# A change to a kernel

A Trainium2 kernel in raw Bass. Each change is traced through the code before it is run; then its result is given, and at the end why.

## The inputs

From the reference program:

~~~python
kernel_name = 'mk_adj_ffn_d4_adj_r2_1bdf22'
~~~

The reference program's inputs, by name, type and shape:

~~~text
x: float32 [16, 512, 128]
adj: int32 [16, 512, 512]
nodemask: float32 [16, 512]
L0_gnn_W: float32 [128, 128]
L0_gnn_a: float32 [256, 1]
L0_ffn_W_in: float32 [128, 644]
L0_ffn_conv_w: float32 [384, 4]
L0_ffn_conv_b: float32 [384]
L0_ffn_dt_bias: float32 [4]
L0_ffn_A_log: float32 [4]
L0_ffn_D: float32 [4]
L0_ffn_norm_w: float32 [256]
L0_ffn_W_out: float32 [256, 128]
L0_ffn_W_lin: float32 [128, 128]
L0_ffn_b_lin: float32 [128]
L1_gnn_W: float32 [128, 128]
L1_gnn_a: float32 [256, 1]
L1_ffn_router_w: float32 [8, 128]
L1_ffn_w1: float32 [8, 128, 128]
L1_ffn_b1: float32 [8, 128]
L1_ffn_w2: float32 [8, 128, 128]
L1_ffn_b2: float32 [8, 128]
L2_gnn_W: float32 [128, 128]
L2_gnn_a: float32 [256, 1]
L2_ffn_Wg: float32 [128, 8]
L2_ffn_bg: float32 [8]
L2_ffn_W1: float32 [8, 128, 512]
L2_ffn_b1: float32 [8, 512]
L2_ffn_W2: float32 [8, 512, 128]
L2_ffn_b2: float32 [8, 128]
L3_gnn_W: float32 [128, 128]
L3_gnn_b: float32 [128]
L3_gnn_a: float32 [4, 64]
L3_ffn_Wr: float32 [128, 8]
L3_ffn_br: float32 [8]
L3_ffn_ln_g: float32 [8, 128]
L3_ffn_ln_b: float32 [8, 128]
L3_ffn_W1: float32 [8, 128, 512]
L3_ffn_b1: float32 [8, 512]
L3_ffn_W2: float32 [8, 512, 128]
L3_ffn_b2: float32 [8, 128]
~~~

## The kernel

This version passes the check below. Parts that the changes do not touch are left out, as marked.

~~~python
import numpy as np
import concourse.bass as bass
from concourse import mybir
from contextlib import ExitStack
F32 = mybir.dt.float32
F32R = mybir.dt.float32r
BF16 = mybir.dt.bfloat16
I32 = mybir.dt.int32
U32 = mybir.dt.uint32
ALU = mybir.AluOpType
ACT = mybir.ActivationFunctionType
AX = mybir.AxisListType
B, N, D = 16, 512, 128
P = 128
R = N // P
PAIRS = B // 2
E = 8
LN_EPS = 1e-5
SLOPE = 0.2
MASKED = -float(2 ** 53)
def pairs(eng, body):
    body(0)
    with eng.Fori(1, PAIRS - 1) as pair:
        body(pair)
    body(PAIRS - 1)
def wait(eng, sem, value):
    if isinstance(value, int) and value <= 0:
        return
    eng.wait_ge(sem, value)
def layer_semaphores(nc, ctx, name):
# ... lines 31 to 34 left out
    def sem(n):
        made.append(nc.alloc_semaphore(name=f"{name}_{n}"))
        return made[-1]
    ctx.callback(clear)
    return sem
def alone(eng, passed):
    eng.sem_inc(passed, 1)
class Chain:
    def __init__(self, eng, sem, per_pair):
        self.eng, self.sem, self.per_pair = eng, sem, per_pair
        self.base, self.count, self.before = 0, 0, 0
    def pair(self, pair):
        self.base, self.count = pair * self.per_pair + self.before, 0
    def end_pair(self):
        assert self.count == self.per_pair, f"chain {self.count}"
    def link(self, ins):
        self.count += 1
        ins.then_inc(self.sem, 1)
# ... lines 53 to 61 stand in the diff
            return ctx.enter_context(nc.sbuf_tensor(f"{name}_{n}", shape, dt))
# ... lines 63 to 118 stand in the diff
            if load:
                x_in, adj, nm = load
                x_v = x_in.rearrange("b (r p) d -> p (b r) d", p=P)
                adj_v = adj.rearrange("b (r p) j -> p (b r) j", p=P)
# ... lines 123 to 129 stand in the diff
                    sp.dma_start(bias_row[:, r, :], bias.partition_broadcast(P)).then_inc(w_loaded, 16)
            if load:
                sp.dma_start(nm_sb[:, :], nm).then_inc(w_loaded, 16)
                def load_adj(pair, half):
# ... lines 134 to 147 stand in the diff
                        load_adj(pair, half)
                for half in range(2):
                    store_mask(PAIRS - 1, half)
# ... lines 151 to 198 stand in the diff
                act.wait_ge(xT_ready, 2 * pair + half + 1)
                nc.scalar.copy(xT[:, half, :], ps_xT[:, :]).then_inc(xT_copied, 1)
# ... lines 201 to 260 stand in the diff
                if load:
                    dve.wait_ge(x_loaded[0], 16)
                    if not (isinstance(pair, int) and pair == 0):
# ... lines 264 to 485 stand in the diff
    NG = E * HC
    LAG = 2
    LATE = LAG + 1
    unit = NG // 8
    S_TRANSPOSE, S_LOGITS, S_TOP, S_TANH, S_COMBINE_W, S_COMB_T, S_COMB_SPLIT = [unit * k for k in range(7)]
    S_OUT = LATE + 2
    S_UPDATE = S_OUT + 1
    S_STATS, S_NORM, S_NORM2 = unit + 1, 5 * unit, 7 * unit
    Hs = F32R if split_h else F32
    HR = 2 if split_h else 4
    ctx = ExitStack()
    with ctx:
        def sb(n, shape, dt=F32):
            return ctx.enter_context(nc.sbuf_tensor(f"{name}_{n}", shape, dt))
        def pb(n):
            return ctx.enter_context(nc.psum_tensor(f"{name}_{n}", [P, 512], F32))
        sem = layer_semaphores(nc, ctx, name)
# ... lines 503 to 511 left out
        with ExitStack() as setup:
            def ssb(n, shape, dt=F32):
                return setup.enter_context(nc.sbuf_tensor(f"{name}_{n}", shape, dt))
# ... lines 515 to 519 left out
            small_loaded, staged = sem("small_loaded"), [sem("staged0"), sem("staged1")]
            split_done, scaled, bias_mm, zeroed, w2_high = [sem(n) for n in ("w_split", "scaled", "bias_mm", "zeroed", "w2_high")]
            with nc.Block() as block:
# ... lines 523 to 528 left out
                def _(sp):
                    for dst, src in small:
                        sp.dma_start(dst, src).then_inc(small_loaded, 16)
                    for e in range(E):
                        wait(sp, split_done, 2 * e - 1)
                        sp.dma_start(stage[:, 0, :], w1[e]).then_inc(staged[0], 16)
                        wait(sp, split_done, 2 * e)
# ... lines 536 to 543 left out
                def _(dve):
# ... lines 545 to 548 left out
                    for e in range(E):
# ... lines 550 to 561 left out
                        if split_h:
                            nc.vector.tensor_copy(w2v, stage[:, 1, :]).then_inc(w2_high, 1)
                            dve.wait_ge(w2_high, e + 1)
                            nc.vector.tensor_tensor(w2l[:, e, :, :].rearrange("p c d -> p (c d)"), stage[:, 1, :],
                                                    w2v.bitcast(F32), ALU.subtract).then_inc(split_done, 1)
# ... lines 567 to 581 left out
        stats, aggr, rstd = sb("stats", [P, 2, R, 6]), sb("aggr", [P, 2, R, 2]), sb("rstd", [P, 2, R])
        xn = sb("xn", [P, 2, R, P])
        xT = sb("xT", [P, N])
# ... lines 585 to 604 left out
        ps_w, ps_xT, ps_small, ps_out = pb("ps_w"), pb("ps_xT"), pb("ps_small"), pb("ps_out")
        stats_ready, rstd_ready, xn_ready = sem("stats_ready"), sem("rstd_ready"), sem("xn_ready")
        stats2_ready, rstd2_ready, xn2_ready = sem("stats2_ready"), sem("rstd2_ready"), sem("xn2_ready")
        xT_ready, xT_copied = sem("xT_ready"), sem("xT_copied")
# ... lines 609 to 612 left out
        out_ready, x_done = sem("out_ready"), sem("x_done")
        dve_chain, pool_chain = sem("dve_chain"), sem("pool_chain")
        def steps(pair, half):
            first = isinstance(pair, int) and pair == 0 and half == 0
# ... lines 617 to 626 left out
            def rstd_of(pair, half):
                b = 2 * pair + half
                pool.wait_ge(stats_ready, b + 1)
                chain.link(nc.gpsimd.tensor_tensor(rstd[:, half, :], aggr[:, half, :, 1], env["eps"][:, :], ALU.add))
                nc.gpsimd.tensor_tensor(rstd[:, half, :], rstd[:, half, :], env["minus_half"][:, :], ALU.pow)\
                  .then_inc(rstd_ready, 1)
# ... lines 633 to 641 left out
                chain.link(nc.gpsimd.tensor_tensor(rstd2[:, :], aggr2[:, :, 1], env["eps"][:, :], ALU.add))
# ... lines 643 to 745 left out
            def normalize(pair, half):
                b = 2 * pair + half
                dve.wait_ge(rstd_ready, b + 1)
                wait(dve, xT_ready, b - 1)
                for r in range(R):
                    ins = nc.vector.tensor_scalar(xn[:, half, r, :], X[:, bass.ds(b * N + r * D, D)],
                                                  aggr[:, half, r, 0:1], rstd[:, half, r:r + 1], ALU.subtract, ALU.mult)
                ins.then_inc(xn_ready, 1)
# ... lines 754 to 979 left out
def mamba_layer(nc, env, name, w_in, conv_w, conv_b, dt_bias, a_log, d_skip, norm_w, w_out_t, w_lin, b_lin):
    X, ident = env["X"], env["ident"]
    INNER, STATE, HEADS, HEAD, TAPS = 256, 64, 4, 64, 4
# ... lines 983 to 985 left out
    PAD = 4
    RH = R * HEADS
    ctx = ExitStack()
    with ctx:
        def sb(n, shape, dt=F32):
            return ctx.enter_context(nc.sbuf_tensor(f"{name}_{n}", shape, dt))
        def pb(n):
            return ctx.enter_context(nc.psum_tensor(f"{name}_{n}", [P, 512], F32))
        sem = layer_semaphores(nc, ctx, name)
# ... lines 995 to 1010 left out
            zeros = ssb("zeros", [P, PAD])
# ... lines 1012 to 1066 left out
        stats, aggr, rstd = sb("stats", [P, 2, R, 6]), sb("aggr", [P, 2, R, 2]), sb("rstd", [P, 2, R])
        xn = sb("xn", [P, 2, R, P])
        xT = sb("xT", [P, N])
# ... lines 1070 to 1076 left out
        rest, exp_rest = sb("rest", [P, RH]), sb("exp_rest", [P, RH])
# ... lines 1078 to 1090 left out
        ps_bc, ps_c1, ps_c2, ps_s, ps_small, ps_c3 = [pb(n) for n in ("ps_bc", "ps_c1", "ps_c2", "ps_s", "ps_small", "ps_c3")]
# ... lines 1092 to 1102 left out
            def body(pair):
                for half in range(2):
                    first = isinstance(pair, int) and pair == 0 and half == 0
                    last = isinstance(pair, int) and pair == PAIRS - 1 and half == 1
                    nxt = (pair, 1) if half == 0 else (pair + 1, 0)
                    for r in range(R):
                        body_of(pair, half, r, first, last, nxt)
# ... lines 1110 to 1113 left out
            def rstd_of(pair, half):
                b = 2 * pair + half
                pool.wait_ge(stats_ready, b + 1)
                chain.link(nc.gpsimd.tensor_tensor(rstd[:, half, :], aggr[:, half, :, 1], env["eps"][:, :], ALU.add))
                nc.gpsimd.tensor_tensor(rstd[:, half, :], rstd[:, half, :], env["minus_half"][:, :], ALU.pow)\
                  .then_inc(rstd_ready, 1)
# ... lines 1120 to 1152 left out
            def body(pair):
                chain.pair(pair)
                inner(pair)
                if not (isinstance(pair, int) and pair == PAIRS - 1):
                    chain.end_pair()
# ... lines 1158 to 1160 left out
            def copy_xT(b):
                act.wait_ge(f_ready, b * FU + 1)
                wait(act, x_split, b)
                wait(act, f_ready, (b - 1) * FU + FU)
                nc.scalar.copy(xT[:, :], ps_f[0][:, :]).then_inc(f_read, 1)
# ... lines 1166 to 1401 left out
            def body(pair):
                chain.pair(pair)
                inner(pair)
                if not (isinstance(pair, int) and pair == PAIRS - 1):
                    chain.end_pair()
# ... lines 1407 to 1410 left out
        def _(pe):
# ... lines 1412 to 1506 left out
            def step(pair, half, r, first, last, nxt):
# ... lines 1508 to 1526 left out
def build(nc, a, out, layers=range(8), only_load=None):
    ctx = ExitStack()
    with ctx:
        X = ctx.enter_context(nc.sbuf_tensor("X", [P, B * N], F32))
        ident = ctx.enter_context(nc.sbuf_tensor("ident", [P, P], F32))
        minus_half = ctx.enter_context(nc.sbuf_tensor("minus_half", [P, R], F32))
        ident_zero, ident_done = (ctx.enter_context(nc.semaphore(n)) for n in ("ident_zero", "ident_done"))
        dve_passed, pool_passed = (ctx.enter_context(nc.semaphore(n)) for n in ("dve_passed", "pool_passed"))
        out_stored = ctx.enter_context(nc.semaphore("out_stored"))
        mask_dram = nc.dram_tensor("mask_dram", [B, P, R * N], BF16, kind="Internal").ap()
        eps = ctx.enter_context(nc.sbuf_tensor("eps", [P, R], F32))
        env = {"X": X, "ident": ident, "minus_half": minus_half, "eps": eps, "mask_dram": mask_dram,
               "dve_passed": dve_passed, "pool_passed": pool_passed}
        with nc.Block() as block:
            @block.gpsimd
            def _(pool):
                nc.gpsimd.memset(minus_half[:, :], -0.5)
                nc.gpsimd.memset(eps[:, :], LN_EPS)
                nc.gpsimd.memset(ident[:, :], 0.0).then_inc(ident_zero, 1)
# ... lines 1546 to 1551 left out
        else:
            gnn_layer(nc, env, "g0", a["L0_gnn_W"], a["L0_gnn_Wt"], a["L0_gnn_A"], 1, elu=True,
                      node_mask=True, load=(a["x"], a["adj"], a["nodemask"]))
# ... lines 1555 to 1574 left out
        with nc.Block() as block:
            @block.sync
            def _(sp):
                out_v = out.rearrange("b (r p) d -> p (b r) d", p=P)
                sp.dma_start(out_v, X[:, :].rearrange("p (t d) -> p t d", d=D)).then_inc(out_stored, 16)
                sp.wait_ge(out_stored, 16)
def _layout(inputs):
    arrays = {k: np.ascontiguousarray(v) for k, v in inputs.items()}
    arrays["nodemask"] = np.ascontiguousarray(inputs["nodemask"].reshape(B * R, P).T)
    for l in range(4):
        w, a = arrays.pop(f"L{l}_gnn_W"), arrays.pop(f"L{l}_gnn_a")
        if l >= 2:
            w = w.T
# ... lines 1588 to 1597 stand in the diff
    arrays["L0_ffn_conv_w"] = np.ascontiguousarray(arrays["L0_ffn_conv_w"].T)
    arrays["L0_ffn_W_out_t"] = np.ascontiguousarray(arrays.pop("L0_ffn_W_out").T)
    arrays["L1_ffn_router_w"] = np.ascontiguousarray(arrays["L1_ffn_router_w"].T)
    for l in (1, 2, 3):
        name = f"L{l}_ffn_b1"
        arrays[name] = np.ascontiguousarray(arrays[name].reshape(-1, P).T)
        arrays[f"L{l}_ffn_b2"] = np.ascontiguousarray(arrays[f"L{l}_ffn_b2"].T)
    for name in ("L3_ffn_ln_g", "L3_ffn_ln_b"):
        arrays[name] = np.ascontiguousarray(arrays[name].T)
# ... lines 1607 to 1618 left out
~~~

## The check

Each version is built for the chip and then run in the instruction-level simulator with its race detector on. The run must end, and the outputs must be finite and agree with the reference within bounds. A version can fail by a data race, a semaphore race, a deadlock, NaN or inf, wrong values, a read of memory that it has not written, or a refusal by the build. The simulator fills memory that was never written with NaN and refuses most reads of bytes that still belong to an earlier tile.

## Change 1, to the kernel above

~~~diff
--- before.py
+++ after.py
@@ -53,9 +53,15 @@
         self.eng.wait_ge(self.sem, self.base + self.count)
     def end_prologue(self):
         self.before, self.count = self.count, 0
-def gnn_layer(nc, env, name, w, wt, a_cols, heads, elu=False, node_mask=None, bias=None, load=None):
+def gnn_layer(nc, env, name, w, wt, a_pad, heads, elu=False, node_mask=None, bias=None, load=None):
     X, ident, mask_dram = env["X"], env["ident"], env["mask_dram"]
     C = D // heads
+    T = heads * R
+    Z_AT, LEAKY_AT, COPY_AT, ATTEND_AT = 5, 4, -1, -2
+    STATS_AT, NORM_AT, XT_AT, ROWS_AT, SPLIT_AT, SIDES_AT, WH_AT = 12, 11, 10, 9, 8, 7, 2
+    MASK_AT = 7
+    FINISH_AT, ELU_AT, UPDATE_AT = -(T + 2), -(T + 3), -(T + 4)
+    TAIL = T + 4
     ctx = ExitStack()
     with ctx:
         def sb(n, shape, dt=F32):
@@ -63,56 +69,70 @@
         def pb(n):
             return ctx.enter_context(nc.psum_tensor(f"{name}_{n}", [P, 512], F32))
         sem = layer_semaphores(nc, ctx, name)
-        w_sb, wt_sb, a_sb = sb("w", [P, D]), sb("wt", [P, D]), sb("a", [P, 2 * heads])
-        wa = sb("wa", [P, 2 * heads])
-        wt_bc = sb("wt_bc", [P, heads, P])
-        stats, aggr = sb("stats", [P, 2, R, 6]), sb("aggr", [P, 2, R, 2])
-        rstd = sb("rstd", [P, 2, R])
+        w_sb, wt_sb, a_sb = sb("w", [P, D]), sb("wt", [P, D]), sb("a", [P, P])
+        wa = sb("wa", [P, P])
+        st_const = sb("st_const", [P, 1])
+        row_lo, row_hi = sb("row_lo", [P, 1]), sb("row_hi", [P, 1])
+        head_lo, head_hi = sb("head_lo", [P, heads]), sb("head_hi", [P, heads])
+        stats, aggr, rstd = sb("stats", [P, 2, R, 6]), sb("aggr", [P, 2, R, 2]), sb("rstd", [P, 2, R])
         xn = sb("xn", [P, 2, R, P])
         xT = sb("xT", [P, 2, N])
         wh = sb("wh", [P, 2, R, D])
-        s_col = sb("s_col", [P, 2, R, heads])
-        tm = sb("tm", [P, 2, R, N])
-        tmax = sb("tmax", [P, 2, R])
-        z_max, top = sb("z_max", [P, R]), sb("top", [P, R])
-        c1, c2 = sb("c1", [P, 2, R]), sb("c2", [P, 2, R])
-        e1, e2 = sb("e1", [P, 2, N]), sb("e2", [P, 2, N])
-        prob = sb("prob", [P, 2, N])
-        probT = sb("probT", [P, 2, R, P])
-        rowsum = sb("rowsum", [P, 2, R, heads])
-        rinv = sb("rinv", [P, R, heads])
+        rows = sb("rows", [P, N], F32R)
+        lhs, rhs = sb("lhs", [P, 2, heads, N], F32R), sb("rhs", [P, 2, N], F32R)
+        score = sb("score", [P, 2, R, N])
+        z_max, z_low, neg_top = sb("z_max", [P, 2, R]), sb("z_low", [P, R]), sb("neg_top", [P, 2, R])
+        prob, probT = sb("prob", [P, R, N]), sb("probT", [P, R, R, P])
+        rowsum, rinv = sb("rowsum", [P, 2, R, heads]), sb("rinv", [P, R, heads])
         att = sb("att", [P, 2, N])
         neg, eneg = sb("neg", [P, N]), sb("eneg", [P, N])
+        mask = sb("mask", [P, 2, R * N], BF16)
         if bias is not None:
-            bias_col = sb("bias_col", [P, 1])
-            bias_lhs = sb("bias_lhs", [P, P])
-            bias_row = sb("bias_row", [P, R, D])
-            st_const = sb("st_const", [P, 2 * heads])
-            s_const = sb("s_const", [P, heads])
-        mask = sb("mask", [P, 2, R * N], BF16)
+            bias_col, bias_row = sb("bias_col", [P, 1]), sb("bias_row", [P, R, D])
         if load:
-            adj_in = sb("adj_in", [P, 2, R, N], I32)
-            nm_sb = sb("nm", [P, B * R])
-        ps_xT, ps_wh, ps_s, ps_out = pb("ps_xT"), pb("ps_wh"), pb("ps_s"), pb("ps_out")
-        ps_t = [pb(f"ps_t{i}") for i in range(2)]
+            adj_in, nm_sb = sb("adj_in", [P, 2, R, N], I32), sb("nm", [P, B * R])
+        ps_xT, ps_wh = pb("ps_xT"), pb("ps_wh")
+        ps_out = [pb(f"ps_out{i}") for i in range(2)]
+        ps_z = [pb(f"ps_z{i}") for i in range(2)]
         ps_pT = [pb(f"ps_pT{i}") for i in range(2)]
-        w_loaded, wa_done, wa_copied, setup_done = sem("w_loaded"), sem("wa_done"), sem("wa_copied"), sem("setup_done")
+        w_loaded, wa_done, wa_copied, consts = [sem(n) for n in ("w_loaded", "wa_done", "wa_copied", "consts")]
         stats_ready, rstd_ready, xn_ready = sem("stats_ready"), sem("rstd_ready"), sem("xn_ready")
-        xT_ready, xT_copied = sem("xT_ready"), sem("xT_copied")
-        wh_ready, wh_copied = sem("wh_ready"), sem("wh_copied")
-        t_ready, bias_ready, exps_ready = sem("t_ready"), sem("bias_ready"), sem("exps_ready")
-        prob_ready, pT_ready, pT_copied = sem("prob_ready"), sem("pT_ready"), sem("pT_copied")
-        out_done, out_used, neg_ready, eneg_ready = sem("out_done"), sem("out_used"), sem("neg_ready"), sem("eneg_ready")
-        att_ready, x_done = sem("att_ready"), sem("x_done")
+        xT_ready, xT_copied, wh_ready, wh_copied = [sem(n) for n in ("xT_ready", "xT_copied", "wh_ready", "wh_copied")]
+        rows_ready, rows_split, sides_ready = sem("rows_ready"), sem("rows_split"), sem("sides_ready")
+        z_ready, scored, leaky_done, top_ready = sem("z_ready"), sem("scored"), sem("leaky_done"), sem("top_ready")
+        prob_ready, pT_ready, pT_copied, out_done = [sem(n) for n in ("prob_ready", "pT_ready", "pT_copied", "out_done")]
+        out_used, neg_ready, eneg_ready, att_ready, x_done = [
+            sem(n) for n in ("out_used", "neg_ready", "eneg_ready", "att_ready", "x_done")]
         dve_chain, pool_chain = sem("dve_chain"), sem("pool_chain")
         if load:
-            x_loaded = [sem("x_loaded0"), sem("x_loaded1")]
-            adj_loaded = [sem("adj_loaded0"), sem("adj_loaded1")]
-            mask_done = sem("mask_done")
-            mask_stored = [sem("mask_stored0"), sem("mask_stored1")]
+            x_loaded, adj_loaded = [sem("x_loaded0"), sem("x_loaded1")], [sem("adj_loaded0"), sem("adj_loaded1")]
+            mask_done, mask_stored = sem("mask_done"), [sem("mask_stored0"), sem("mask_stored1")]
         else:
             mask_loaded = [sem("mask_loaded0"), sem("mask_loaded1")]
-            half_free = sem("half_free")
+        def tile_at(pair, half, k, ahead):
+            turn, rest = divmod(half * T + k + ahead, 2 * T)
+            if isinstance(pair, int) and not 0 <= pair + turn < PAIRS:
+                return None
+            return pair + turn, rest // T, rest % T // R, rest % R
+        def graph_at(pair, half, k, ahead):
+            t = tile_at(pair, half, k, ahead)
+            return t[:2] if t and t[2:] == (0, 0) else None
+        def tile_number(pair, half, h, r):
+            return (2 * pair + half) * T + h * R + r
+        def walk(eng, step):
+            before = -(-STATS_AT // T)
+            for k in range(-before * T, 0):
+                step(0, 0, k)
+            for k in range(2 * T):
+                step(0, k // T, k % T)
+            with eng.Fori(1, PAIRS - 2) as pair:
+                for k in range(2 * T):
+                    step(pair, k // T, k % T)
+            for pair in (PAIRS - 2, PAIRS - 1):
+                for k in range(2 * T):
+                    step(pair, k // T, k % T)
+            for k in range(TAIL - T + 1):
+                step(PAIRS, 0, k)
         block = ctx.enter_context(nc.Block())
         @block.sync
         def _(sp):
@@ -123,7 +143,7 @@
                 sp.dma_start(X[:, 0:2 * N].rearrange("p (t d) -> p t d", d=D), x_v[:, 0:2 * R, :]).then_inc(x_loaded[0], 16)
             sp.dma_start(w_sb[:, :], w).then_inc(w_loaded, 16)
             sp.dma_start(wt_sb[:, :], wt).then_inc(w_loaded, 16)
-            sp.dma_start(a_sb[:, :], a_cols).then_inc(w_loaded, 16)
+            sp.dma_start(a_sb[:, :], a_pad).then_inc(w_loaded, 16)
             if bias is not None:
                 sp.dma_start(bias_col[:, :], bias.rearrange("(p o) -> p o", o=1)).then_inc(w_loaded, 16)
                 for r in range(R):
@@ -134,14 +154,14 @@
                     wait(sp, mask_done, 2 * pair + half - 1)
                     sp.dma_start(adj_in[:, half, :, :], adj_v[:, bass.ds((2 * pair + half) * R, R), :])\
                       .then_inc(adj_loaded[half], 16)
-                load_adj(0, 0)
-                load_adj(0, 1)
-                sp.dma_start(X[:, 2 * N:B * N].rearrange("p (t d) -> p t d", d=D), x_v[:, 2 * R:, :]).then_inc(x_loaded[1], 16)
                 def store_mask(pair, half):
                     b = 2 * pair + half
                     sp.wait_ge(mask_done, b + 1)
                     sp.dma_start(mask_dram[bass.ds(b, 1)].rearrange("b p n -> p (b n)"), mask[:, half, :])\
                       .then_inc(mask_stored[half], 16)
+                load_adj(0, 0)
+                load_adj(0, 1)
+                sp.dma_start(X[:, 2 * N:B * N].rearrange("p (t d) -> p t d", d=D), x_v[:, 2 * R:, :]).then_inc(x_loaded[1], 16)
                 with sp.Fori(1, PAIRS) as pair:
                     for half in range(2):
                         store_mask(pair - 1, half)
@@ -151,48 +171,62 @@
                 for half in range(2):
                     sp.wait_ge(mask_stored[half], 16 * PAIRS)
             else:
-                with sp.Fori(0, PAIRS) as pair:
-                    for half in range(2):
-                        b = 2 * pair + half
-                        sp.wait_ge(half_free, b + 1)
-                        sp.dma_start(mask[:, half, :], mask_dram[bass.ds(b, 1)].rearrange("b p n -> p (b n)"))\
-                          .then_inc(mask_loaded[half], 16)
+                def load_mask(pair, half):
+                    wait(sp, scored, (2 * pair + half - 1) * T)
+                    sp.dma_start(mask[:, half, :], mask_dram[bass.ds(2 * pair + half, 1)].rearrange("b p n -> p (b n)"))\
+                      .then_inc(mask_loaded[half], 16)
+                load_mask(0, 0)
+                load_mask(0, 1)
+                with sp.Fori(1, PAIRS) as pair:
+                    load_mask(pair, 0)
+                    load_mask(pair, 1)
         n_loads = 16 * (3 + (1 + R if bias is not None else 0) + (1 if load else 0))
         @block.gpsimd
         def _(pool):
             def rstd_of(pair, half):
                 b = 2 * pair + half
                 pool.wait_ge(stats_ready, b + 1)
-                chain.link(nc.gpsimd.tensor_tensor(rstd[:, half, :], aggr[:, half, :, 1], env["eps"][:, :], ALU.add))
+                nc.gpsimd.tensor_tensor(rstd[:, half, :], aggr[:, half, :, 1], env["eps"][:, :], ALU.add)\
+                  .then_inc(pool_chain, 1)
+                pool.wait_ge(pool_chain, b + 1)
                 nc.gpsimd.tensor_tensor(rstd[:, half, :], rstd[:, half, :], env["minus_half"][:, :], ALU.pow)\
                   .then_inc(rstd_ready, 1)
+            def sides(pair, half):
+                b = 2 * pair + half
+                pool.wait_ge(rows_split, 3 * b + 3)
+                alone(pool, env["pool_passed"])
+                wait(pool, z_ready, (b - 1) * T)
+                alone(pool, env["pool_passed"])
+                for h in range(heads):
+                    nc.gpsimd.tensor_scalar(lhs[:, half, h, :], rows[:, :].bitcast(F32), head_lo[:, h:h + 1], head_hi[:, h:h + 1],
+                                            ALU.mult, ALU.add)
+                nc.gpsimd.tensor_scalar(rhs[:, half, :], rows[:, :].bitcast(F32), row_hi[:, :], row_lo[:, :], ALU.mult, ALU.add)\
+                    .then_inc(sides_ready, 1)
             def residual(pair, half):
                 b = 2 * pair + half
                 pool.wait_ge(att_ready, b + 1)
-                if bias is not None:
-                    chain.link(nc.gpsimd.tensor_tensor(att[:, half, :], att[:, half, :],
-                                                       bias_row[:, :, :].rearrange("p r d -> p (r d)"), ALU.add))
                 alone(pool, env["pool_passed"])
                 nc.gpsimd.tensor_tensor(X[:, bass.ts(b, N)], X[:, bass.ts(b, N)], att[:, half, :], ALU.add)\
-                  .then_inc(x_done, 1)
-            chain = Chain(pool, pool_chain, 0)
-            if bias is not None:
-                pool.wait_ge(w_loaded, n_loads)
-            rstd_of(0, 0)
-            rstd_of(0, 1)
-            chain.end_prologue()
-            chain.per_pair = 4 if bias is not None else 2
-            def body(pair):
-                last = isinstance(pair, int) and pair == PAIRS - 1
-                chain.pair(pair)
-                for half in range(2):
-                    if not last:
-                        rstd_of(pair + 1, half)
-                    if not elu:
-                        residual(pair, half)
-                if not last:
-                    chain.end_pair()
-            pairs(pool, body)
+                    .then_inc(x_done, 1)
+            nc.gpsimd.memset(row_lo[0:64, :], 1.0)
+            nc.gpsimd.memset(row_lo[64:P, :], 0.0)
+            nc.gpsimd.memset(row_hi[0:64, :], 0.0)
+            nc.gpsimd.memset(row_hi[64:P, :], 1.0)
+            nc.gpsimd.memset(head_hi[0:64, :], 0.0)
+            nc.gpsimd.memset(head_lo[64:P, :], 0.0).then_inc(consts, 1)
+            pool.wait_ge(consts, 1)
+            nc.gpsimd.tensor_tensor(head_lo[0:64, :], ident[0:64, 0:heads], ident[0:64, 32:32 + heads], ALU.add)
+            nc.gpsimd.tensor_tensor(head_hi[64:P, :], ident[64:P, 64:64 + heads], ident[64:P, 96:96 + heads], ALU.add)\
+                .then_inc(consts, 1)
+            pool.wait_ge(consts, 2)
+            def step(pair, half, k):
+                if g := graph_at(pair, half, k, STATS_AT):
+                    rstd_of(*g)
+                if g := graph_at(pair, half, k, SIDES_AT):
+                    sides(*g)
+                if not elu and (g := graph_at(pair, half, k, UPDATE_AT)):
+                    residual(*g)
+            walk(pool, step)
         @block.scalar
         def _(act):
             def copy_xT(pair, half):
@@ -201,60 +235,43 @@
             def copy_wh(pair, half):
                 b = 2 * pair + half
                 act.wait_ge(wh_ready, b + 1)
-                wait(act, bias_ready, heads * (b - 1))
-                nc.scalar.copy(wh[:, half, :, :].rearrange("p r d -> p (r d)"), ps_wh[:, :])
-                nc.scalar.copy(s_col[:, half, :, :].rearrange("p r h -> p (r h)"), ps_s[:, 0:R * heads])\
-                  .then_inc(wh_copied, 1)
-            def exps(unit, u2, r):
+                wait(act, out_done, (b - 1) * T)
+                nc.scalar.copy(wh[:, half, :, :].rearrange("p r d -> p (r d)"), ps_wh[:, :]).then_inc(wh_copied, 1)
+            def exp(pair, half, h, r):
+                n = tile_number(pair, half, h, r)
                 if r == 0:
-                    act.wait_ge(bias_ready, unit + 1)
-                wait(act, prob_ready, unit * R + r - 1)
-                nc.scalar.activation(e1[:, r % 2, :], tm[:, u2, r, :], ACT.Exp, bias=c1[:, u2, r:r + 1])
-                nc.scalar.activation(e2[:, r % 2, :], tm[:, u2, r, :], ACT.Exp, bias=c2[:, u2, r:r + 1], scale=SLOPE)\
-                  .then_inc(exps_ready, 1)
-            def copy_pT(unit, r):
-                n = unit * R + r
+                    act.wait_ge(top_ready, (2 * pair + half) * heads + h + 1)
+                wait(act, pT_ready, n - R + 1)
+                if h == 0 and r == 0:
+                    wait(act, out_used, 2 * pair + half - 1)
+                nc.scalar.activation(prob[:, r, :], score[:, (half * heads + h) % 2, r, :], ACT.Exp,
+                                     bias=neg_top[:, (half * heads + h) % 2, r:r + 1],
+                                     accum_out=rowsum[:, half, r, h:h + 1]).then_inc(prob_ready, 1)
+            def copy_pT(pair, half, h, r):
+                n = tile_number(pair, half, h, r)
                 act.wait_ge(pT_ready, n + 1)
-                wait(act, out_done, n - 1)
-                nc.scalar.copy(probT[:, r % 2, :, :].rearrange("p c i -> p (c i)"), ps_pT[r % 2][:, :])\
-                  .then_inc(pT_copied, 1)
-            def elu_exp(b):
-                act.wait_ge(neg_ready, b + 1)
+                wait(act, out_done, n - R + 1)
+                nc.scalar.copy(probT[:, r, :, :].rearrange("p c i -> p (c i)"), ps_pT[r % 2][:, :]).then_inc(pT_copied, 1)
+            def elu_exp(pair, half):
+                act.wait_ge(neg_ready, 2 * pair + half + 1)
                 nc.scalar.activation(eneg[:, :], neg[:, :], ACT.Exp).then_inc(eneg_ready, 1)
             act.wait_ge(wa_done, 1)
-            nc.scalar.copy(wa[:, :], ps_s[:, 0:2 * heads]).then_inc(wa_copied, 1)
-            copy_xT(0, 0)
-            copy_wh(0, 0)
-            def body(pair):
-                first = isinstance(pair, int) and pair == 0
-                last = isinstance(pair, int) and pair == PAIRS - 1
-                for half in range(2):
-                    b = 2 * pair + half
-                    following = (pair, 1) if half == 0 else (pair + 1, 0)
-                    for h in range(heads):
-                        unit = b * heads + h
-                        u2 = (half * heads + h) % 2
-                        ahead = h == heads - 1 and not (last and half == 1)
-                        if ahead:
-                            copy_xT(*following)
-                        exps(unit, u2, 0)
-                        exps(unit, u2, 1)
-                        if ahead:
-                            copy_wh(*following)
-                        if elu and h == 0 and not (first and half == 0):
-                            elu_exp(b - 1)
-                        copy_pT(unit, 0)
-                        exps(unit, u2, 2)
-                        copy_pT(unit, 1)
-                        exps(unit, u2, 3)
-                        copy_pT(unit, 2)
-                        copy_pT(unit, 3)
-            pairs(act, body)
-            if elu:
-                elu_exp(B - 1)
+            nc.scalar.copy(wa[:, :], ps_wh[:, 0:P]).then_inc(wa_copied, 1)
+            nc.scalar.copy(st_const[:, :], ps_wh[:, P:P + 1]).then_inc(wa_copied, 1)
+            def step(pair, half, k):
+                if g := graph_at(pair, half, k, XT_AT):
+                    copy_xT(*g)
+                if t := tile_at(pair, half, k, 0):
+                    exp(*t)
+                if g := graph_at(pair, half, k, WH_AT):
+                    copy_wh(*g)
+                if t := tile_at(pair, half, k, COPY_AT):
+                    copy_pT(*t)
+                if elu and (g := graph_at(pair, half, k, ELU_AT)):
+                    elu_exp(*g)
+            walk(act, step)
         @block.vector
         def _(dve):
-            chain = Chain(dve, dve_chain, 0)
             def graph_stats(pair, half):
                 b = 2 * pair + half
                 wait(dve, xn_ready, b - 1)
@@ -264,222 +281,184 @@
                         dve.wait_ge(x_loaded[1], 16)
                 for r in range(R):
                     ins = nc.vector.bn_stats(stats[:, half, r, :], X[:, bass.ds(b * N + r * D, D)])
-                chain.link(ins)
+                ins.then_inc(dve_chain, 1)
+                dve.wait_ge(dve_chain, b + 1)
                 alone(dve, env["dve_passed"])
                 for r in range(R):
                     ins = nc.vector.bn_aggr(aggr[:, half, r, :], stats[:, half, r, :])
                 ins.then_inc(stats_ready, 1)
+            def normalize(pair, half):
+                b = 2 * pair + half
+                dve.wait_ge(rstd_ready, b + 1)
+                wait(dve, xT_ready, b - 1)
+                for r in range(R):
+                    ins = nc.vector.tensor_scalar(xn[:, half, r, :], X[:, bass.ds(b * N + r * D, D)],
+                                                  aggr[:, half, r, 0:1], rstd[:, half, r:r + 1], ALU.subtract, ALU.mult)
+                ins.then_inc(xn_ready, 1)
             def make_mask(pair, half):
                 dve.wait_ge(adj_loaded[half], 16 * (pair + 1))
                 wait(dve, mask_stored[half], 16 * pair)
                 nc.vector.tensor_scalar(mask[:, half, :], adj_in[:, half, :, :].rearrange("p r j -> p (r j)"),
                                         0.0, MASKED, ALU.is_le, ALU.mult).then_inc(mask_done, 1)
-            def normalize(pair, half):
-                b = 2 * pair + half
-                dve.wait_ge(rstd_ready, b + 1)
-                wait(dve, xT_ready, b - 1)
-                for r in range(R):
-                    ins = nc.vector.tensor_scalar(xn[:, half, r, :], X[:, bass.ds(b * N + r * D, D)],
-                                                  aggr[:, half, r, 0:1], rstd[:, half, r:r + 1], ALU.subtract, ALU.mult)
-                ins.then_inc(xn_ready, 1)
+            def split_rows(pair, half):
+                b = 2 * pair + half
+                dve.wait_ge(rows_ready, b + 1)
+                wait(dve, sides_ready, b)
+                nc.vector.tensor_scalar(rows[:, :], ps_xT[:, :], st_const[:, :], None, ALU.add).then_inc(rows_split, 1)
+                dve.wait_ge(rows_split, 3 * b + 1)
+                for q in (32, 96):
+                    nc.vector.scalar_tensor_tensor(rows[q:q + 32, :], ps_xT[q:q + 32, :], st_const[q:q + 32, :],
+                                                   rows[q:q + 32, :].bitcast(F32), ALU.add, ALU.subtract)\
+                        .then_inc(rows_split, 1)
             def scores(pair, half, h, r):
-                b = 2 * pair + half
-                unit = b * heads + h
-                u2 = (half * heads + h) % 2
-                if r == 0:
-                    dve.wait_ge(t_ready, unit + 1)
+                n = tile_number(pair, half, h, r)
+                dve.wait_ge(z_ready, n + 1)
                 if h == 0 and r == 0:
                     if load:
-                        dve.wait_ge(mask_done, b + 1)
+                        dve.wait_ge(mask_done, 2 * pair + half + 1)
                     else:
                         dve.wait_ge(mask_loaded[half], 16 * (pair + 1))
-                if r == 0:
-                    alone(dve, env["dve_passed"])
-                ins = nc.vector.tensor_tensor_reduce(out=tm[:, u2, r, :], in0=ps_t[u2][:, :],
-                                                     in1=mask[:, half, r * N:(r + 1) * N],
-                                                     scale=1.0, scalar=-3.0e38, op0=ALU.add, op1=ALU.max,
-                                                     accum_out=tmax[:, u2, r:r + 1])
-                return ins
-            def shifts(pair, half, h, ins):
-                b = 2 * pair + half
+                wait(dve, prob_ready, n - 2 * R + 1)
+                alone(dve, env["dve_passed"])
                 u2 = (half * heads + h) % 2
-                chain.link(ins)
-                dve.wait_ge(wh_copied, b + 1)
-                s = s_col[:, half, :, h]
-                if bias is not None:
-                    chain.link(nc.vector.tensor_scalar(s, s, s_const[:, h:h + 1], None, ALU.add))
-                chain.link(nc.vector.tensor_tensor(z_max[:, :], tmax[:, u2, :], s, ALU.add))
-                chain.link(nc.vector.scalar_tensor_tensor(top[:, :], z_max[:, :], SLOPE, z_max[:, :], ALU.mult, ALU.max))
-                ins = nc.vector.tensor_tensor(c1[:, u2, :], s, top[:, :], ALU.subtract)
-                if not load and h == heads - 1:
-                    ins.then_inc(half_free, 1)
-                nc.vector.scalar_tensor_tensor(c2[:, u2, :], s, SLOPE, top[:, :], ALU.mult, ALU.subtract)\
-                  .then_inc(bias_ready, 1)
-            def probs(pair, half, h, r):
-                n = ((2 * pair + half) * heads + h) * R + r
-                dve.wait_ge(exps_ready, n + 1)
-                wait(dve, pT_ready, n - 1)
-                nc.vector.scalar_tensor_tensor(prob[:, r % 2, :], e1[:, r % 2, :], 1.0, e2[:, r % 2, :], ALU.mult, ALU.max,
-                                               accum_out=rowsum[:, half, r, h:h + 1]).then_inc(prob_ready, 1)
+                nc.vector.tensor_tensor_reduce(out=score[:, u2, r, :], in0=ps_z[r % 2][:, :],
+                                               in1=mask[:, half, r * N:(r + 1) * N],
+                                               scale=1.0, scalar=-3.0e38, op0=ALU.add, op1=ALU.max,
+                                               accum_out=z_max[:, u2, r:r + 1]).then_inc(scored, 1)
+            def leaky(pair, half, h, r):
+                n = tile_number(pair, half, h, r)
+                u2 = (half * heads + h) % 2
+                dve.wait_ge(scored, n + 1)
+                nc.vector.scalar_tensor_tensor(score[:, u2, r, :], score[:, u2, r, :], SLOPE, score[:, u2, r, :],
+                                               ALU.mult, ALU.max).then_inc(leaky_done, 1)
+            def top(pair, half, h):
+                u = (2 * pair + half) * heads + h
+                u2 = (half * heads + h) % 2
+                nc.vector.tensor_scalar(z_low[:, :], z_max[:, u2, :], -SLOPE, None, ALU.mult).then_inc(leaky_done, 1)
+                dve.wait_ge(leaky_done, (u + 1) * (R + 1))
+                nc.vector.scalar_tensor_tensor(neg_top[:, u2, :], z_max[:, u2, :], -1.0, z_low[:, :], ALU.mult, ALU.min)\
+                    .then_inc(top_ready, 1)
             def finish(pair, half):
                 b = 2 * pair + half
-                dve.wait_ge(prob_ready, (b + 1) * heads * R)
-                chain.link(nc.vector.reciprocal(rinv[:, :, :], rowsum[:, half, :, :]))
+                dve.wait_ge(prob_ready, (b + 1) * T)
+                nc.vector.reciprocal(rinv[:, :, :], rowsum[:, half, :, :]).then_inc(finish_chain, 1)
+                dve.wait_ge(finish_chain, links * b + 1)
                 if node_mask is not None:
-                    chain.link(nc.vector.tensor_tensor(rinv[:, :, 0], rinv[:, :, 0], nm_sb[:, bass.ds(b * R, R)], ALU.mult))
-                dve.wait_ge(out_done, (b + 1) * heads * R)
+                    nc.vector.tensor_tensor(rinv[:, :, 0], rinv[:, :, 0], nm_sb[:, bass.ds(b * R, R)], ALU.mult)\
+                        .then_inc(finish_chain, 1)
+                    dve.wait_ge(finish_chain, links * b + 2)
+                dve.wait_ge(out_done, (b + 1) * T)
                 if not elu:
                     wait(dve, x_done, b - 1)
-                ins = nc.vector.tensor_tensor(att[:, half, :].rearrange("p (r h c) -> p r h c", r=R, h=heads),
-                                              ps_out[:, :].rearrange("p (r h c) -> p r h c", r=R, h=heads),
-                                              rinv[:, :, :].unsqueeze(3).to_broadcast([P, R, heads, C]), ALU.mult)
+                nc.vector.tensor_tensor(att[:, half, :].rearrange("p (r h c) -> p r h c", r=R, h=heads),
+                                        ps_out[half][:, :].rearrange("p (r h c) -> p r h c", r=R, h=heads),
+                                        rinv[:, :, :].unsqueeze(3).to_broadcast([P, R, heads, C]), ALU.mult)\
+                    .then_inc(out_used, 1)
+                dve.wait_ge(out_used, b + 1)
                 if elu:
-                    ins.then_inc(out_used, 1)
-                    dve.wait_ge(out_used, b + 1)
                     wait(dve, eneg_ready, b)
                     nc.vector.tensor_scalar(neg[:, :], att[:, half, :], 0.0, None, ALU.min).then_inc(neg_ready, 1)
-                else:
-                    ins.then_inc(att_ready, 1)
-            def elu_finish(b, half):
+                elif bias is not None:
+                    nc.vector.tensor_tensor(att[:, half, :], att[:, half, :], bias_row[:, :, :].rearrange("p r d -> p (r d)"),
+                                            ALU.add).then_inc(att_ready, 1)
+            def elu_update(pair, half):
+                b = 2 * pair + half
                 dve.wait_ge(eneg_ready, b + 1)
-                chain.link(nc.vector.scalar_tensor_tensor(att[:, half, :], att[:, half, :], 0.0, eneg[:, :], ALU.max, ALU.add))
+                nc.vector.scalar_tensor_tensor(att[:, half, :], att[:, half, :], 0.0, eneg[:, :], ALU.max, ALU.add)\
+                    .then_inc(att_ready, 1)
+                dve.wait_ge(att_ready, b + 1)
                 nc.vector.scalar_tensor_tensor(X[:, bass.ts(b, N)], att[:, half, :], -1.0, X[:, bass.ts(b, N)],
                                                ALU.add, ALU.add).then_inc(x_done, 1)
-            if not load:
-                dve.sem_inc(half_free, 2)
-            graph_stats(0, 0)
-            graph_stats(0, 1)
-            normalize(0, 0)
-            if load:
-                make_mask(0, 0)
-            normalize(0, 1)
-            if load:
-                make_mask(0, 1)
+            finish_chain = sem("finish_chain")
+            links = 2 if node_mask is not None else 1
             dve.wait_ge(w_loaded, n_loads)
-            dve.wait_ge(wa_copied, 1)
-            if bias is not None:
-                nc.vector.tensor_copy(bias_lhs[:, :], bias_col[:, :].to_broadcast([P, P]))
-            nc.vector.tensor_copy(wt_bc[:, :, :], wa[:, heads:2 * heads].unsqueeze(2).to_broadcast([P, heads, P]))\
-              .then_inc(setup_done, 1)
-            if bias is not None:
-                dve.wait_ge(wa_done, 2)
-                nc.vector.tensor_copy(st_const[:, :], ps_s[:, 64:64 + 2 * heads]).then_inc(setup_done, 1)
-                dve.wait_ge(setup_done, 2)
-                chain.link(nc.vector.tensor_tensor(s_const[:, :], st_const[:, 0:heads], st_const[:, heads:], ALU.add))
-            for r in range(R):
-                ins = scores(0, 0, 0, r)
-            shifts(0, 0, 0, ins)
-            chain.end_prologue()
-            n_shift = 4 if bias is not None else 3
-            chain.per_pair = 2 + 2 * heads * n_shift + 2 * (2 if node_mask is not None else 1) + (2 if elu else 0)
-            def body(pair):
-                first = isinstance(pair, int) and pair == 0
-                last = isinstance(pair, int) and pair == PAIRS - 1
-                chain.pair(pair)
-                for half in range(2):
-                    b = 2 * pair + half
-                    for h in range(heads):
-                        if h < heads - 1:
-                            nxt = (pair, half, h + 1)
-                        else:
-                            nxt = (pair, 1, 0) if half == 0 else (pair + 1, 0, 0)
-                        ahead = not (last and half == 1 and h == heads - 1)
-                        probs(pair, half, h, 0)
-                        if h == 0 and not last:
-                            graph_stats(pair + 1, half)
-                        probs(pair, half, h, 1)
-                        if elu and h == 0 and not (first and half == 0):
-                            elu_finish(b - 1, 1 - half)
-                        if ahead:
-                            scores(*nxt, 0)
-                        probs(pair, half, h, 2)
-                        if ahead:
-                            scores(*nxt, 1)
-                        probs(pair, half, h, 3)
-                        if ahead:
-                            scores(*nxt, 2)
-                            shifts(*nxt, scores(*nxt, 3))
-                    finish(pair, half)
-                    if not last:
-                        normalize(pair + 1, half)
-                        if load:
-                            make_mask(pair + 1, half)
-                if not (first or last):
-                    chain.end_pair()
-                elif first:
-                    chain.before -= chain.per_pair - chain.count
-            pairs(dve, body)
-            if elu:
-                elu_finish(B - 1, 1)
-                dve.wait_ge(x_done, B)
-            else:
-                dve.wait_ge(x_done, B)
+            dve.wait_ge(wa_copied, 2)
+            def step(pair, half, k):
+                if g := graph_at(pair, half, k, STATS_AT):
+                    graph_stats(*g)
+                if t := tile_at(pair, half, k, Z_AT):
+                    scores(*t)
+                if g := graph_at(pair, half, k, NORM_AT):
+                    normalize(*g)
+                if load and (g := graph_at(pair, half, k, MASK_AT)):
+                    make_mask(*g)
+                if t := tile_at(pair, half, k, LEAKY_AT):
+                    leaky(*t)
+                    if t[3] == R - 1:
+                        top(*t[:3])
+                if g := graph_at(pair, half, k, SPLIT_AT):
+                    split_rows(*g)
+                if g := graph_at(pair, half, k, FINISH_AT):
+                    finish(*g)
+                if elu and (g := graph_at(pair, half, k, UPDATE_AT)):
+                    elu_update(*g)
+            walk(dve, step)
+            dve.wait_ge(x_done, B)
         @block.tensor
         def _(pe):
-            def front(pair, half):
+            def transpose_x(pair, half):
                 b = 2 * pair + half
                 pe.wait_ge(xn_ready, b + 1)
+                wait(pe, rows_split, 3 * b)
                 for r in range(R):
                     ins = nc.tensor.transpose(ps_xT[:, r * P:(r + 1) * P], xn[:, half, r, :], ident[:, :])
                 ins.then_inc(xT_ready, 1)
+            def rows_of(pair, half):
+                b = 2 * pair + half
                 pe.wait_ge(xT_copied, b + 1)
+                nc.tensor.matmul(ps_xT[:, :], wa[:, :], xT[:, half, :], start=True, stop=True).then_inc(rows_ready, 1)
+            def wh_of(pair, half):
+                b = 2 * pair + half
                 wait(pe, wh_copied, b)
                 for r in range(R):
-                    nc.tensor.matmul(ps_wh[:, r * P:(r + 1) * P], xT[:, half, r * P:(r + 1) * P], w_sb[:, :],
-                                     start=True, stop=True)
-                for r in range(R):
-                    ins = nc.tensor.matmul(ps_s[:, r * heads:(r + 1) * heads], xT[:, half, r * P:(r + 1) * P],
-                                           wa[:, 0:heads], start=True, stop=True)
+                    ins = nc.tensor.matmul(ps_wh[:, r * P:(r + 1) * P], xT[:, half, r * P:(r + 1) * P], w_sb[:, :],
+                                           start=True, stop=True)
                 ins.then_inc(wh_ready, 1)
-            def t_rows(pair, half, h):
-                unit = (2 * pair + half) * heads + h
-                wait(pe, bias_ready, unit - 1)
-                nc.tensor.matmul(ps_t[(half * heads + h) % 2][:, :], wt_bc[:, h, :], xT[:, half, :],
-                                 start=True, stop=True).then_inc(t_ready, 1)
-            def transpose_probs(unit, r):
-                n = unit * R + r
+            def z_of(pair, half, h, r):
+                n = tile_number(pair, half, h, r)
+                if h == 0 and r == 0:
+                    pe.wait_ge(sides_ready, 2 * pair + half + 1)
+                wait(pe, scored, n - 1)
+                nc.tensor.matmul(ps_z[r % 2][:, :], lhs[:, half, h, r * P:(r + 1) * P], rhs[:, half, :],
+                                 start=True, stop=True).then_inc(z_ready, 1)
+            def transpose_probs(pair, half, h, r):
+                n = tile_number(pair, half, h, r)
                 pe.wait_ge(prob_ready, n + 1)
                 wait(pe, pT_copied, n - 1)
                 for c in range(R):
-                    ins = nc.tensor.transpose(ps_pT[r % 2][:, c * P:(c + 1) * P], prob[:, r % 2, c * P:(c + 1) * P],
-                                              ident[:, :])
+                    ins = nc.tensor.transpose(ps_pT[r % 2][:, c * P:(c + 1) * P], prob[:, r, c * P:(c + 1) * P], ident[:, :])
                 ins.then_inc(pT_ready, 1)
             def attend(pair, half, h, r):
                 b = 2 * pair + half
-                n = (b * heads + h) * R + r
+                n = tile_number(pair, half, h, r)
                 if h == 0 and r == 0:
-                    wait(pe, out_used if elu else att_ready, b)
+                    wait(pe, out_used, b - 1)
+                    pe.wait_ge(wh_copied, b + 1)
                 pe.wait_ge(pT_copied, n + 1)
                 for c in range(R):
-                    ins = nc.tensor.matmul(ps_out[:, r * D + h * C:r * D + (h + 1) * C], probT[:, r % 2, c, :],
+                    ins = nc.tensor.matmul(ps_out[half][:, r * D + h * C:r * D + (h + 1) * C], probT[:, r, c, :],
                                            wh[:, half, c, h * C:(h + 1) * C], start=c == 0, stop=c == R - 1)
                 ins.then_inc(out_done, 1)
             pe.wait_ge(w_loaded, n_loads)
-            nc.tensor.matmul(ps_s[:, 0:2 * heads], wt_sb[:, :], a_sb[:, :], start=True, stop=True).then_inc(wa_done, 1)
-            pe.wait_ge(setup_done, 1)
-            if bias is not None:
-                nc.tensor.matmul(ps_s[:, 64:64 + 2 * heads], bias_lhs[:, :], a_sb[:, :], start=True, stop=True)\
-                  .then_inc(wa_done, 1)
-                pe.wait_ge(setup_done, 2)
-            front(0, 0)
-            t_rows(0, 0, 0)
-            def body(pair):
-                last = isinstance(pair, int) and pair == PAIRS - 1
-                for half in range(2):
-                    for h in range(heads):
-                        unit = (2 * pair + half) * heads + h
-                        if h < heads - 1:
-                            t_rows(pair, half, h + 1)
-                        elif not (last and half == 1):
-                            following = (pair, 1) if half == 0 else (pair + 1, 0)
-                            front(*following)
-                            t_rows(*following, 0)
-                        for r in range(R):
-                            transpose_probs(unit, r)
-                            if r >= 1:
-                                attend(pair, half, h, r - 1)
-                        attend(pair, half, h, R - 1)
-            pairs(pe, body)
+            nc.tensor.matmul(ps_wh[:, 0:P], wt_sb[:, :], a_sb[:, :], start=True, stop=True)
+            nc.tensor.matmul(ps_wh[:, P:P + 1], a_sb[:, :], bias_col[:, :] if bias is not None else a_sb[:, P - 1:P],
+                             start=True, stop=True).then_inc(wa_done, 1)
+            pe.wait_ge(wa_copied, 2)
+            pe.wait_ge(consts, 2)
+            def step(pair, half, k):
+                if t := tile_at(pair, half, k, Z_AT):
+                    z_of(*t)
+                if g := graph_at(pair, half, k, ROWS_AT):
+                    rows_of(*g)
+                if t := tile_at(pair, half, k, ATTEND_AT):
+                    attend(*t)
+                if g := graph_at(pair, half, k, WH_AT):
+                    wh_of(*g)
+                if g := graph_at(pair, half, k, XT_AT):
+                    transpose_x(*g)
+                if t := tile_at(pair, half, k, 0):
+                    transpose_probs(*t)
+            walk(pe, step)
 def moe_layer(nc, env, name, w1, b1, w2, b2, router, router_bias, hidden, keep_tokens=False, own_ln=None, split_h=True):
     X, ident = env["X"], env["ident"]
     HC = hidden // P
@@ -1588,10 +1567,10 @@
         arrays[f"L{l}_gnn_W"], arrays[f"L{l}_gnn_Wt"] = np.ascontiguousarray(w), np.ascontiguousarray(w.T)
         heads = a.shape[0] if l == 3 else 1
         a = a.reshape(heads, 2, D // heads)
-        cols = np.zeros((D, 2 * heads), a.dtype)
+        cols = np.zeros((D, P), a.dtype)
         for h in range(heads):
-            for side in range(2):
-                cols[h * (D // heads):(h + 1) * (D // heads), side * heads + h] = a[h, side]
+            for q in range(4):
+                cols[h * (D // heads):(h + 1) * (D // heads), 32 * q + h] = a[h, q // 2]
         arrays[f"L{l}_gnn_A"] = cols
     for name in ("L0_ffn_conv_b", "L0_ffn_norm_w"):
         arrays[name] = np.ascontiguousarray(arrays[name].reshape(-1, P).T)
~~~

### Trace

1. Hunks in order.
 - Signature: `a_cols` becomes `a_pad`. New constants `T = heads * R`, the `*_AT` offsets, `TAIL`.
 - Buffers: `a_sb`/`wa` widen to [P, P]. `rows`, `lhs`, `rhs` (F32R), `score`, `neg_top`, `st_const` and selector columns are added. `prob`/`probT` get R slots. PSUM: `ps_xT, ps_wh, ps_out[2], ps_z[2], ps_pT[2]`.
 - Semaphores are renamed; `tile_at`, `graph_at`, `walk` are new.
 - SP: `load_mask` waits on `scored`.
 - Pool: `sides`, selector setup, `residual` without bias.
 - ACT: one `exp` per tile. DVE: `split_rows`, `scores`, `leaky`, `top`, `finish`, `elu_update`. PE: `rows_of`, `z_of`.
 - `_layout`: `cols` is (D, P), with four copies at `32 * q + h`.

2. `walk`, heads=1, T=4. `before = 3`, so k runs -12..-1. Stats at k=-12 gives divmod(0, 8) = (0,0), graph (0,0); k=-8 gives (0,1). Fori covers pairs 1..5; the largest index is 4+3+12=19, turn 2, pair 7, in range. Pairs 6 and 7 are ints, so `None` guards them. Tail: k=0..4 at pair 8; update offset -8 at k=4 gives -4, turn -1, rest 4, graph (7,1). For T=16, offset -20 at k=4 gives -16, again (7,1). Every graph is met once.

3. Write time as tau = graph*T + k. Per graph g: stats gT-12, norm gT-11, transpose and copy xT gT-10, rows gT-9, split gT-8, sides gT-7, z and scores n-5, leaky n-4, exp and transpose n, copy n+1, attend n+2, finish gT+T+2, update gT+T+4. Is a wait aimed at something later?
 - `exp` needs `top_ready`: `top` runs at tau 4u-1. Closed.
 - `transpose_probs(n)` needs `prob_ready` from ACT's same step; ahead of `exp`, ACT does only `copy_xT`, which needs PE's `transpose_x`, issued before `transpose_probs` in the same step. No cycle.
 - `copy_wh` needs `wh_of`, placed before `transpose_probs` on PE. Closed.
 - `finish` needs the last attend at gT+T+1. `elu_exp` at gT+T+3 lies between `finish` and `elu_update`. Closed.

4. Does `copy_xT(g)` overwrite `xT[:, half]` while `wh_of(g-2)` reads it? With T=4, `wh_of(g-2)` is at 4g-10, the same step as `transpose_x(g)`. PE's step calls `wh_of` before `transpose_x`, and the Trainium skill's TensorE page states that matmuls complete in program order, so `xT_ready >= g+1` implies those reads ended. With T=16 the read is far earlier. The order inside `step` closes it.

5. Setup. PE writes `ps_wh[:, 0:P]` and column P; ACT copies both, giving `wa_copied` 2. Without bias the moving operand is `a_sb[:, P - 1:P]`. Column 127 would need h=31, so it is zero and `st_const` is 0. The second `start=True` clears bits, not the first product's data. `wa = w @ a` as before; all 128 columns of `a_sb` arrive by DMA under `n_loads`.

6. `split_rows`. The first write covers all rows with the rounded sum, count 3b+1; then q=32 and q=96 replace themselves by the remainder, to 3b+3. Columns of q=0,1 use `a[h, 0]` and q=2,3 use `a[h, 1]`, so rows h and 32+h are high and low of one side. Each instruction has one PSUM tensor and one SBUF tensor starting in the same quadrant. `wait(dve, sides_ready, b)` protects `rows` from Pool's earlier reads.

7. Do the selectors give s_i + t_j? `head_lo` is one at h and 32+h and zero from 64 up; `head_hi` is one at 64+h and 96+h and zero below. `rhs` is 1 on rows 0..63 and `rows` above. The product is s_hi+s_lo+t_hi+t_lo. `st_const` enters each side once, the former sum. The four memsets and two additions fill every partition before `consts` reaches 2, awaited by Pool before use. `lhs[half]` reuse waits `z_ready >= (b-1)*T`, all of graph b-2.

8. Scores. `z_of(n)` waits `scored >= n-1`, tile n-2 of the same bank. `scores(n)` waits `prob_ready >= n-7`, the exp of tile n-8, which held `score[u2, r]`; by r=3 this covers `neg_top[u2]` too. `leaky_done`: four plus one per unit, and the wait is `(u + 1) * (R + 1)`, so for u=0 it is 5. `z_max` is visible because `leaky` at r=3 waited for `scored`. The shift is -max(z, 0.2z). A fully masked row has z about -2^53, and both sides use the same 0.2 product, so the exponent is 0 and the row is uniform as before.

9. `prob[r]` waits for the transpose of n-4; `probT[r]` waits for the attend of n-4; `ps_pT` for the copy of n-2; `ps_out[half]` and `rowsum[half]` for `out_used >= b-1`; `wh[half]` for `out_done >= (b-1)*T`. In a bank of `ps_out` each group's four matmuls run together, so a later clear of written bits harms no open sum.

10. `ps_xT`: `rows_of` waits `xT_copied`, and `transpose_x` waits `rows_split >= 3b`, after the third reader. Bank total is 2+2+2+2 = 8, exactly the bank count.

11. `mask`. In g0, `make_mask(g)` at 4g-7 follows `scores(g-2)`, last at 4g-10, whose `scored` count DVE waits for in `leaky` at 4g-9, and the store is awaited. In later layers `load_mask` waits for (g-1)T scored tiles, all of g-2; loads 0 and 1 skip the wait.

12. `finish`. Without node mask links=1 and the waits are b+1; with it 2b+1, 2b+2. `finish_chain` is made inside the block, but the callback registered earlier in `ctx` runs after the block exits. Can `att_ready` stay at zero? With neither elu nor bias no line increments it, and `residual` would hang. The calls of the later layers are left out; g0 has elu, and `elu_update` increments it. That stays open, with no printed call of that kind.

13. Symbolic waits near zero: Fori pair 1, turn -1, `finish(0,1)` gives `x_done >= 0`, trivially met. No negative value arises there, since `finish(0,0)` runs in the unrolled pair 0.

14. ELU reuse: `elu_exp(g)` overwrites `eneg` after `neg_ready`, raised in `finish(g)` at gT+T+2, after `elu_update(g-1)` at gT+4. For T=4 that is gT+6 against gT+4. `neg` reuse waits `eneg_ready >= b`. Closed.

15. Weighing. No printed line yields a fault. The riskiest new access is the `xT` overwrite with T=4, closed by `wh_of` preceding `transpose_x` in PE's `step`. What remains is the unseen combination of layer flags and the build's view of the F32R operands. The forecast is a pass.

Verdict before the run: it passes the check (chance of passing: 81 in 100).

### Result

The version deadlocked.

~~~text
DeadlockException: Deadlock detected!
simulate(): machine quiescent with 5 timeline(s) still parked — deadlock:
  The program has branches, so an instruction said to be still to come may never run.
  Core 0: PL is stuck at I-5450 (EventSemaphore, just before kernel.py:209): g1_att_ready (Sem130) is 0 and must be >= 1. Nothing found on this core adds to it under that name.
  Core 0: DVE is stuck at I-26407 (FusedRegOps, just before kernel.py:324): g1_z_ready (Sem119) is 16 and must be >= 17. PE I-6599 (Matmult, kernel.py:422) adds 1 on each pass of its loop, and PE is stuck in that loop at I-26421; 18 more instructions would add to it.
  Core 0: SP is stuck at I-26381 (FusedRegOps, just before kernel.py:176): g1_scored (Sem120) is 16 and must be >= 20. DVE I-26701 (ISA, kernel.py:324) adds 1 on each pass of its loop, and DVE is stuck in that loop at I-26407; 18 more instructions would add to it.
  Core 0: PE is stuck at I-26421 (FusedRegOps, just before kernel.py:422): g1_sides_ready (Sem118) is 4 and must be >= 5. PL I-5471 (TensorScalarPtr, kernel.py:203) would add 1, but comes 8 instructions after I-5450, where PL is stuck; 3 more instructions would add to it.
  Core 0: ACT is stuck at I-26395 (FusedRegOps, just before kernel.py:247): g1_top_ready (Sem122) is 3 and must be >= 4. DVE I-6160 (TensorScalarPtr, kernel.py:339) would add 1, but comes 8 instructions after I-26407, where DVE is stuck; 4 more instructions would add to it.
~~~

## Trying a fix

Step 12 left this case open: `g1_att_ready` is 0 and Pool needs 1, so g1 likely has neither `elu` nor `bias`. The other four parked engines follow from Pool. The repair has `residual` wait for `out_used`, already raised by the `att` write there.

~~~diff
--- before.py
+++ after.py
@@ -205,5 +205,5 @@
             def residual(pair, half):
                 b = 2 * pair + half
-                pool.wait_ge(att_ready, b + 1)
+                pool.wait_ge(att_ready if bias is not None else out_used, b + 1)
                 alone(pool, env["pool_passed"])
                 nc.gpsimd.tensor_tensor(X[:, bass.ts(b, N)], X[:, bass.ts(b, N)], att[:, half, :], ALU.add)\
~~~

Without bias, the multiply that writes `att[:, half, :]` raises `out_used` to b+1, so Pool reads finished data; with bias it still waits for the addition. DVE waits for each count before the next graph, and `x_done` guards reuse of `att`. No semaphore or buffer is added. The remaining risks are the symbolic `x_done >= 0` of step 13 and faults in later layers, which this deadlock kept from running. A pass is likelier than not. Chance of passing: 82 in 100.

The patched version passed the check.

The run confirms that waiting on `out_used` ends the deadlock and that this check finds no second fault; the patched version was not run on a chip. The patch cures the fault and gives up nothing of the change: without bias, `residual` waits for the multiply that finishes `att`. The call that makes g1 is among the lines left out, but the stuck `residual` and its unraised semaphore themselves bear out the try's "likely". Another place to mend, not run here, is `finish`, with an increment of `att_ready` when both flags are off.

## Why change 1 failed

The deciding rule comes from the code and the message: a wait for a count above zero needs increments that reach that count on every path that emits it. Before the change, the `else:` in `finish` with `ins.then_inc(att_ready, 1)` supplied one on every path without `elu`. A chip would hang too; the Trainium skill's page on debugging hangs lists unsatisfiable semaphore waits as a cause.

The trace in hindsight. Step 12 reached the fault but left it open for lack of a printed call, and step 15 outweighed it with "No printed line yields a fault". The calls of later layers are left out, but the signature's defaults are exactly `elu=False` and `bias=None`, `not elu` guards a live `residual`, and the removed code served this path whatever the bias. The diff put `elif bias is not None:` in place of `else:`, so the loss of a still-needed increment was visible as a strong sign of a hang.

Step 3 also tested cross-engine waits without including `residual`, although Pool issues both it and `sides` in one queue. Step 7 miscounts the selector setup: "The four memsets" are six in the printed code, two each for `row_lo` and `row_hi` and one each for `head_hi` and `head_lo`. Its conclusion that every partition is filled still holds. Step 13's reading of the symbolic wait at zero is consistent with the pass of the patched version.

To carry over. When a rewrite drops a semaphore increment or moves it into a flag branch, list the increment for every flag combination under which its wait is still emitted, the signature's defaults first. A combination with a wait and no increment should drive the forecast, unless the calls are known never to use it.
